# A change to a kernel

A Trainium2 kernel in Tile. Each change is traced through the code before it is run; then its result is given, and at the end why.

## The inputs

The reference program's inputs, by name, type and shape:

~~~text
L0_attn_hidden_states: float32 [1, 2048, 512]
L0_attn_q_w: float32 [512, 512]
L0_attn_q_b: float32 [512]
L0_attn_k_w: float32 [512, 512]
L0_attn_k_b: float32 [512]
L0_attn_v_w: float32 [512, 512]
L0_attn_v_b: float32 [512]
L0_attn_o_w: float32 [512, 512]
L0_attn_o_b: float32 [512]
L0_ffn_sw1: float32 [256, 512]
L0_ffn_swg: float32 [256, 512]
L0_ffn_sw2: float32 [512, 256]
L0_ffn_rw1: float32 [16, 256, 128]
L0_ffn_rwg: float32 [16, 256, 128]
L0_ffn_rw2: float32 [16, 128, 256]
L0_ffn_Wg: float32 [16, 512]
L0_ffn_Wdown: float32 [128, 512]
L0_ffn_Wup: float32 [512, 128]
L0_ffn_biases: float32 [16]
L1_attn_w_qkv: float32 [512, 1536]
L1_attn_w_out: float32 [512, 512]
L1_attn_q_gamma: float32 [32]
L1_attn_k_gamma: float32 [32]
L1_ffn_w_router: float32 [512]
L1_ffn_wq: float32 [512, 2048]
L1_ffn_bq: float32 [2048]
L1_ffn_wk: float32 [512, 1024]
L1_ffn_bk: float32 [1024]
L1_ffn_wv: float32 [512, 1024]
L1_ffn_bv: float32 [1024]
L1_ffn_wo: float32 [2048, 512]
L1_ffn_w_gate: float32 [512, 2048]
L1_ffn_w_up: float32 [512, 2048]
L1_ffn_w_down: float32 [2048, 512]
L1_ffn_ln1_w: float32 [512]
L1_ffn_ln2_w: float32 [512]
~~~

## The kernel

This version passes the check below. Parts that the changes do not touch are left out, as marked.

~~~python
import math
from contextlib import ExitStack
from itertools import chain
import numpy as np
import concourse.bass as bass
import concourse.tile as tile
from concourse import mybir
from concourse._compat import with_exitstack
from concourse.masks import make_block_diagonal, make_identity
F32 = mybir.dt.float32
BF16 = mybir.dt.bfloat16
AF = mybir.ActivationFunctionType
ALU = mybir.AluOpType
AX = mybir.AxisListType
PSUM = bass.MemoryType.PSUM
P = 128
T = 2048
NT = T // P
D = 512
NC = D // P
HEADS, HD = 16, 32
TB = 512
NTB = T // TB
E, TOPK, LAT, HID = 16, 8, 128, 256
WIN = 1024
NWB = WIN // P + 1
K2 = T // 8
NH2, NKV2, HD2 = 16, 8, 128
INTER = 2048
NEG = -1e30
LOW = -3e38
@with_exitstack
def two_layer_kernel(ctx: ExitStack, tc: tile.TileContext, a: dict, out: bass.AP):
    nc = tc.nc
    V, S, G, PE = nc.vector, nc.scalar, nc.gpsimd, nc.tensor
    cpool = ctx.enter_context(tc.tile_pool(name="consts", bufs=1))
    keep = ctx.enter_context(tc.tile_pool(name="keep", bufs=1))
    def const(shape, name, pool=cpool, dtype=F32):
        return pool.tile(shape, dtype, tag=name, name=name)
# ... lines 40 to 55 left out
    def load(eng, dst, src):
        eng.dma_start(out=dst, in_=src)
    def layernorm_stats(pool, dst, src, name):
        st = pool.tile([P, 6], F32, tag="bnst", name=name)
        V.bn_stats(out=st, in_=src)
        V.bn_aggr(out=dst, in_=st)
    def rsqrt_into(dst, var, eps, scale=1.0):
        S.activation(dst, var, AF.Sqrt, bias=eps, scale=scale)
        V.reciprocal(dst, dst)
    def normed(first, xr, pool):
        n = len(xr)
        mean = mv2[:, first : first + n, 0]
        rs = pool.tile([P, 4], F32, tag="rs2", name=f"rs2_{first}")
        sb = pool.tile([P, 2, 4], F32, tag="sb2", name=f"sb2_{first}")
# ... lines 70 to 72 left out
        for i, xt in enumerate(xr):
            t = first + i
            rows = slice(t * P, (t + 1) * P)
            xn = pool.tile([P, D], F32, tag="xn2", name=f"xn2_{t}")
            V.tensor_scalar(xn, xt, mv2[:, t, 0:1], rs[:, i : i + 1], ALU.subtract, ALU.mult)
            load(nc.sync, xn_d[rows, :], xn)
            sj = pool.tile([P, D], F32, tag="sj", name=f"sj_{t}", bufs=1)
# ... lines 80 to 86 left out
    def transpose4(pool, src_of, dst, name, copy, tag="tr"):
        tp = pool.tile([P, NC, P], F32, tag=tag, name=name)
        for c in range(NC):
            PE.transpose(tp[:, c, :], src_of(c), ident)
        copy(dst, tp)
    def vcopy(o, i):
        V.tensor_copy(o, i)
    def scopy(o, i):
        S.copy(o, i)
    wq_in = ExitStack()
    wq_pool = wq_in.enter_context(tc.tile_pool(name="wqp", bufs=1, side="right"))
# ... lines 98 to 100 left out
    with ExitStack() as l0:
        xp = xp_in.enter_context(tc.tile_pool(name="xp", bufs=1, side="right"))
        w0 = l0.enter_context(tc.tile_pool(name="w0", bufs=1))
        def weight(name, shape, src, pool=w0):
            t = const(shape, name, pool)
            load(nc.sync, t, src)
            return t
# ... lines 108 to 113 left out
        with ExitStack() as p1:
            w1 = p1.enter_context(tc.tile_pool(name="w1", bufs=1))
            wk1 = p1.enter_context(tc.tile_pool(name="wk1", bufs=2))
            ps_kv = p1.enter_context(tc.tile_pool(name="ps_kv", bufs=1, space=PSUM))
            ps1 = p1.enter_context(tc.tile_pool(name="ps1", bufs=2, space=PSUM))
            kc = "(c p) o -> p c o"
            x = {}
            def load_x(t):
                x[t] = wk1.tile([P, D], F32, tag="x", name=f"x_{t}", bufs=8)
                load(nc.sync, x[t], a["x"][t * P : (t + 1) * P, :])
# ... lines 124 to 154 left out
            def stats(lo, hi):
                for t in range(lo, hi):
                    layernorm_stats(wk1, mv[:, t, :], x[t], f"st_{t}")
                rsqrt_into(rstd[:, lo:hi], mv[:, lo:hi, 1], eps5)
            stats(0, 1)
            stats(1, 4)
            def gates(b):
                parts = ps1.tile([P, TB], F32, tag="mm", name=f"pgp_{b}")
                for c in range(NC):
                    PE.matmul(
                        parts[c * HD : (c + 1) * HD, :], WgT[:, c, :], xnT[b][:, c, :],
                        start=True, stop=True, skip_group_check=True,
                    )
                gp = wk1.tile([P, TB], F32, tag="gp", name=f"gp_{b}", bufs=1)
                scopy(gp, parts)
                pg = ps1.tile([P, 4, E], F32, tag="tr", name=f"pg_{b}")
                for i in range(4):
                    PE.matmul(
                        pg[:, i, :], gp[:, i * P : (i + 1) * P], fold, start=True, stop=True
                    )
                S.activation(prob[:, 4 * b : 4 * b + 4, :], pg, AF.Exp, scale=-1.0)
            def ranked(b):
# ... lines 177 to 179 left out
                sc = wk1.tile([P, 4, E], F32, tag="sc", name=f"sc_{b}", bufs=1)
                V.tensor_tensor(sc, pr, rb.unsqueeze(1).to_broadcast([P, 4, E]), ALU.add)
                for i in range(4):
                    other = sc[:, i, :].unsqueeze(1).to_broadcast([P, E, E])
                    own = sc[:, i, :].unsqueeze(2).to_broadcast([P, E, E])
                    gt = wk1.tile([P, E, E], F32, tag="gt", name=f"gt_{b}_{i}")
                    eq = wk1.tile([P, E, E], F32, tag="eq", name=f"eq_{b}_{i}")
                    V.tensor_tensor(gt, other, own, ALU.is_gt)
                    V.tensor_tensor(eq, other, own, ALU.is_equal)
                    V.tensor_tensor(eq, eq, tie, ALU.mult)
                    V.tensor_tensor(gt, gt, eq, ALU.add)
                    V.tensor_reduce(rank[:, 4 * b + i, :], gt, AX.X, ALU.add)
            gx = [ps_kv.tile([P, D], F32, tag=f"gx{g}", name=f"gx{g}") for g in range(NC)]
            def gathered(t, kk, xn):
                for g in range(NC):
                    PE.matmul(
                        gx[g], kk[:, g * P : (g + 1) * P], xn, start=t == 0, stop=t == NT - 1
                    )
            before = None
            for t in range(NT):
                tok = slice(t * P, (t + 1) * P)
                xt = xnT[t // 4][:, :, t % 4 * P : (t % 4 + 1) * P]
                if t % 4 == 0 and t + 4 < NT:
                    for u in range(t + 4, t + 8):
                        load_x(u)
# ... lines 205 to 225 left out
                xn = wk1.tile([P, D], F32, tag="xn", name=f"xn_{t}", bufs=3)
                V.tensor_scalar(
                    xn, x[t], mv[:, t, 0:1], rstd[:, t : t + 1], ALU.subtract, ALU.mult
                )
                G.tensor_tensor(x[t], x[t], ob, ALU.add)
# ... lines 231 to 234 left out
                pk = ps1.tile([P, D], F32, tag="mm", name=f"pk_{t}")
                for c in range(NC):
                    PE.matmul(pk, xt[:, c, :], k_wT[:, c, :], start=c == 0, stop=c == NC - 1)
                kk = wk1.tile([P, D], F32, tag="kk", name=f"kk_{t}")
                V.tensor_tensor(kk, pk, kb, ALU.add)
                ke = wk1.tile([P, D], F32, tag="ke", name=f"ke_{t}")
# ... lines 241 to 246 left out
                before = t, kk, xn
                if t % 4 == 3 and t < NT - 1:
                    gates(t // 4)
                    ranked(t // 4)
            gathered(*before)
            gs = []
            for g in range(NC):
                gs.append(wk1.tile([P, D], F32, tag="gs", name=f"gs_{g}", bufs=4))
                (vcopy if g % 2 else scopy)(gs[g], gx[g])
            gates(NTB - 1)
            def turned_g(g):
                gT = wk1.tile([P, NC, P], F32, tag="ke", name=f"gT_{g}")
                transpose4(
                    ps1, lambda c: gs[g][:, c * P : (c + 1) * P], gT, f"trg_{g}",
                    scopy,
                )
                return gT
            gT = turned_g(0)
            for g in range(NC):
                cols = slice(g * P, (g + 1) * P)
                this, gT = gT, turned_g(g + 1) if g < NC - 1 else None
                kv = ps1.tile([P, P + 1], F32, tag="mm", name=f"kv_{g}")
                for c in range(NC):
                    PE.matmul(
                        kv[:, 0:P], this[:, c, :], v_wT[:, c, cols], start=c == 0, stop=c == NC - 1
                    )
                PE.matmul(kv[:, P : P + 1], ksum[:, cols], ones, start=True, stop=True)
                ks = wk1.tile([P, 1], F32, tag="ks", name=f"ks_{g}")
                vcopy(ks, kv[:, P : P + 1])
                V.scalar_tensor_tensor(bd[:, g, :], vb[:, cols], ks, kv[:, 0:P], ALU.mult, ALU.add)
                V.tensor_tensor(bd[:, g, :], bd[:, g, :], bmask, ALU.mult)
                V.tensor_scalar_mul(bdz[:, g, :], bmask, ks)
            ranked(NTB - 1)
        with ExitStack() as p3:
            wk = p3.enter_context(tc.tile_pool(name="wk3", bufs=2, reuse_waits="tile"))
            ps_acc = p3.enter_context(
                tc.tile_pool(name="ps_acc", bufs=1, space=PSUM, reuse_waits="tile")
            )
            ps = p3.enter_context(tc.tile_pool(name="ps3", bufs=7, space=PSUM, reuse_waits="tile"))
            def mm(name):
                return ps.tile([P, TB], F32, tag="mm", name=name)
            def glu(pa, pg, dst, name):
                r = wk.tile([P, TB], F32, tag="r", name=f"r_{name}")
                S.activation(r, pg, AF.Relu)
                S.activation(r, r, AF.Square)
                V.tensor_tensor(dst, pa, r, ALU.mult)
            class Head:
                def __init__(self, b):
                    self.b = b
                    self.atT = wk.tile([P, NC, TB], F32, tag="atT", name=f"atT_{b}")
                    self.sh = wk.tile([P, 2, TB], F32, tag="sh", name=f"sh_{b}")
                def projected(self, g):
# ... lines 299 to 305 left out
                    qe = wk.tile([P, TB], F32, tag="qe", name=f"qe_{b}_{g}")
                    V.tensor_scalar(qe, pq, q_b[:, g : g + 1], 0.0, ALU.add, ALU.min)
                    qr = wk.tile([P, TB], F32, tag="qr", name=f"qr_{b}_{g}")
# ... lines 309 to 312 left out
                def divided(self, g, qe, qr):
                    b = self.b
                    pz = mm(f"pz_{b}_{g}")
                    PE.matmul(pz, bdz[:, g, :], qe, start=True, stop=True)
                    V.tensor_scalar_add(qr, pz, 1e-6)
                    V.reciprocal(qr, qr)
                    V.tensor_tensor(self.atT[:, g, :], qe, qr, ALU.mult)
                def latent(self):
                    b = self.b
                    pl = mm(f"pl_{b}")
                    for c in range(NC):
                        PE.matmul(
                            pl, WdT[:, c, :], xnT[b][:, c, :], start=c == 0, stop=c == NC - 1
                        )
                    self.xl = wk.tile([P, TB], F32, tag="xl", name=f"xl_{b}")
                    scopy(self.xl, pl)
                def shared(self, j):
                    b = self.b
                    hb = slice(j * P, (j + 1) * P)
                    pa, pg = mm(f"sa_{b}_{j}"), mm(f"sg_{b}_{j}")
                    for wT, pp in ((swgT, pg), (sw1T, pa)):
                        for c in range(NC):
                            PE.matmul(
                                pp, wT[:, c, hb], xnT[b][:, c, :],
                                start=c == 0, stop=c == NC - 1,
                            )
                    glu(pa, pg, self.sh[:, j, :], f"s{b}_{j}")
# ... lines 340 to 354 left out
            def expert_weights():
                V.scalar_tensor_tensor(prob, rank, TOPK - 0.5, prob, ALU.is_lt, ALU.mult)
                V.tensor_reduce(psm, prob, AX.X, ALU.add)
                V.reciprocal(psm, psm)
                V.scalar_tensor_tensor(
                    rank, prob, 2.5, psm.unsqueeze(2).to_broadcast([P, NT, E]), ALU.mult, ALU.mult
                )
                for q in range(NTB):
# ... lines 363 to 367 left out
                    ws = wk.tile([E, TB], F32, tag="xw", name=f"ws_{q}", bufs=3)
                    scopy(ws, wp)
                    load(nc.sync, w_d[:, q * TB : (q + 1) * TB], ws)
            def folded():
                for g in range(NC):
                    pb = mm(f"pb_{g}")
                    PE.transpose(pb[:, 0:P], bd[:, g, :], ident)
                    scopy(bd[:, g, :], pb[:, 0:P])
                for g in range(NC):
                    pw = mm(f"pw_{g}")
                    PE.matmul(pw, bd[:, g, :], o_wT[:, g, :], start=True, stop=True)
                    scopy(o_wT[:, g, :], pw)
            head = Head(0)
# ... lines 381 to 388 left out
            for b in range(NTB):
# ... lines 390 to 393 left out
                acc = ps_acc.tile([P, TB], F32, tag="acc", name=f"acc_{b}")
                late = []
                def gathered(behind):
                    while len(late) > behind:
                        e, j, h = late.pop(0)
                        PE.matmul(
                            acc, rw2T[:, j, e, :], h,
                            start=e == 0 and j == 0, stop=e == E - 1 and j == 1,
                        )
                for e in range(E):
                    xw = wk.tile([P, TB], F32, tag="xw", name=f"xw_{b}_{e}", bufs=3)
                    load(
                        nc.sync, xw, w_d[e : e + 1, b * TB : (b + 1) * TB].partition_broadcast(P)
                    )
                    V.tensor_tensor(xw, xw, xl, ALU.mult)
                    for j in range(2):
                        hb = slice(j * P, (j + 1) * P)
                        pg = mm(f"eg_{b}_{e}_{j}")
                        PE.matmul(pg, rwgT[:, e, hb], xl, start=True, stop=True)
                        pa = mm(f"ea_{b}_{e}_{j}")
                        PE.matmul(pa, rw1T[:, e, hb], xw, start=True, stop=True)
                        h = wk.tile([P, TB], F32, tag="h", name=f"h_{b}_{e}_{j}", bufs=4)
                        glu(pa, pg, h, f"e{b}_{e}_{j}")
# ... lines 417 to 421 left out
                accT = wk.tile([P, TB], F32, tag="accT", name=f"accT_{b}", bufs=1)
                scopy(accT, acc)
                if b == NTB - 1:
                    xp_in.close()
                    def pool(name, bufs):
                        return p4.enter_context(
                            tc.tile_pool(name=name, bufs=bufs, side="right", reuse_waits="tile")
                        )
                    w4, xq, xt4 = pool("w4", 1), pool("xq", 3), pool("xt4", 3)
                    xnq = {}
                    def load_xn(t):
                        xnq[t] = xq.tile([P, D], F32, tag="xn", name=f"xnq_{t}")
                        load(nc.sync, xnq[t], xn_d[t * P : (t + 1) * P, :])
                    def turned(t, pool, tag):
                        xn = xnq.pop(t)
                        if t + 2 < NT:
                            load_xn(t + 2)
                        xnt = xt4.tile([P, NC, P], F32, tag="xnt", name=f"xnt_{t}")
                        transpose4(
                            pool, lambda c: xn[:, c * P : (c + 1) * P], xnt, f"tr2_{t}", scopy, tag
                        )
                        return xnt
                    load_xn(0)
                    w_v = const([P, NC, D], "w_v", w4)
                    load(
                        nc.sync, w_v,
                        a["w_qkv"][:, 2 * D : 3 * D].rearrange("(c p) o -> p c o", p=P),
                    )
                    load_xn(1)
                xr = []
                for i in range(TB // P):
                    t = b * (TB // P) + i
                    xr.append(wk.tile([P, D], F32, tag="xr", name=f"xr_{t}", bufs=4))
                    load(nc.sync, xr[i], res_d[t * P : (t + 1) * P, :])
                for i in range(TB // P):
                    t = b * (TB // P) + i
                    tok = slice(i * P, (i + 1) * P)
                    if t == NT - 1:
                        xnt = turned(0, ps, "mm")
                    po = mm(f"po_{b}_{i}")
                    for g in range(NC):
                        PE.matmul(po, atT[:, g, tok], o_wT[:, g, :], start=g == 0, stop=False)
                    for j in range(2):
                        PE.matmul(po, sh[:, j, tok], sw2T[:, j, :], start=False, stop=False)
                    PE.matmul(po, accT[:, tok], WuT, start=False, stop=True)
                    V.tensor_tensor(xr[i], po, xr[i], ALU.add)
                    layernorm_stats(wk, mv2[:, t, :], xr[i], f"st2_{t}")
                    if b == NTB - 1:
                        normed(t, xr[i : i + 1], wk)
                if b < NTB - 1:
                    normed(b * (TB // P), xr, wk)
    l1 = ctx.enter_context(tc.tile_pool(name="l1", bufs=1, reuse_waits="tile"))
    ident_b = const([P, P], "ident_b", l1, BF16)
    G.tensor_copy(ident_b, ident)
    mask = const([P, 3, P], "mask", l1)
    maskT = const([P, 2, P], "maskT", l1)
    maskT_b = const([P, 2, P], "maskT_b", l1, BF16)
    mask_b = const([P, 3, P], "mask_b", l1, BF16)
    for m in (mask, maskT):
        G.memset(m, 0.0)
    for m, step, mult in (
        (mask[:, 0, :], 1, -1), (mask[:, 2, :], -1, 1), (maskT[:, 0, :], -1, 1), (maskT[:, 1, :], 1, -1)
    ):
        G.affine_select(
            out=m, in_=m, pattern=[[step, P]], compare_op=ALU.is_ge, fill=NEG, base=0,
            channel_multiplier=mult,
        )
    G.tensor_copy(mask_b, mask)
    G.tensor_copy(maskT_b, maskT)
    ones_b = const([P, P], "ones_b", l1, BF16)
    G.memset(ones_b, 1.0)
    ones_f = const([P, HD], "ones_f", l1)
    G.memset(ones_f, 1.0)
    idx = const([P, 2], "idx", l1, mybir.dt.int32)
    zero = const([P, 1], "zero", l1)
    listed = const([P, 2, 2], "listed", l1)
    xs = const([P, 2, D], "xs", l1)
    rope2 = const([P, 2, P], "rope2", l1)
    row_d = tc.dram_tile([P, NT], F32, name="row_d")
    v_d = tc.dram_tile([T, D], F32, name="v_d")
    list_d = [tc.dram_tile([K2 + T, 2], F32, name=f"list_d{n}") for n in range(4)]
    qkv = ctx.enter_context(tc.tile_pool(name="qkv", bufs=1, reuse_waits="tile"))
    qT = const([P, NC, T], "qT", qkv)
    kT = const([P, NC, T], "kT", qkv)
    negT = const([P, NC, T], "negT", qkv, BF16)
    parts, mxs, nms = [], [], []
    for n in range(2):
        pn = const([P, NC, 4, HD], f"parts{n}", l1, BF16)
        G.memset(pn, 0.0)
        parts.append(pn)
        mxs.append(const([P, NC, 4, 3], f"mx{n}", l1))
        nms.append(const([P, NC, 4, 2], f"nm{n}", l1))
    def maxima(i, ps_a):
        nb = min(i + 1, NWB)
        kb0 = i + 1 - nb
        nch = -(-nb // 4)
        mx, nm, pn = mxs[i % 2], nms[i % 2], parts[i % 2]
        for g in range(NC):
            lo = 0
            for c in range(nch):
                w = nb // nch + (c < nb % nch)
                ks = slice((kb0 + lo) * P, (kb0 + lo + w) * P)
                edge = nb == NWB and c == 0
                last = c == nch - 1
                pS = ps_a.tile([P, 4, 4 * P], F32, tag="a", name=f"pa_{i}_{g}_{c}")
                for h in range(4):
                    r = slice(h * HD, (h + 1) * HD)
                    PE.matmul(
                        pS[:, h, : w * P], qT[r, g, i * P : (i + 1) * P], kT[r, g, ks],
                        start=True, stop=not (edge or last),
                    )
                for h in range(4):
                    if edge:
                        PE.matmul(pS[:, h, 0:P], ident_b, mask_b[:, 0, :], start=False, stop=True)
                    if last:
                        PE.matmul(
                            pS[:, h, (w - 1) * P : w * P], ident_b, mask_b[:, 2, :],
                            start=False, stop=True,
                        )
                V.tensor_reduce(mx[:, g, :, c], pS[:, :, : w * P], AX.X, ALU.max)
                yield
                lo += w
        V.tensor_reduce(nm[:, :, :, 0], mx[:, :, :, :nch], AX.X, ALU.max, negate=True)
        V.tensor_reduce(pn[:, :, :, 0], nm[:, :, :, 0:1], AX.X, ALU.max)
        V.tensor_reduce(nm[:, :, :, 1], pn[:, :, :, 0:1], AX.X, ALU.max, negate=True)
        with nc.allow_low_precision(reason="the low part of a split in two"):
            V.tensor_reduce(pn[:, :, :, 1], nm, AX.X, ALU.add)
        def turn(pool, tag):
            tn = pool.tile([P, NC, P], BF16, tag=tag, name=f"tn_{i}")
            for g in range(NC):
                PE.transpose(tn[:, g, :], pn[:, g].rearrange("p h d -> p (h d)"), ident_b)
            scopy(negT[:, :, i * P : (i + 1) * P], tn)
        yield turn
    class Steps:
        def __init__(self, ps_a):
            self.ps_a, self.pool, self.tag, self.rate = ps_a, None, None, 0.0
            self.steps, self.now, self.owed, self.done, self.turn = iter(()), -1, 0.0, 0, None
        def place(self, pool, tag, rate):
            self.pool, self.tag, self.rate = pool, tag, rate
        def some(self, below=NT, weight=1.0):
            self.owed += self.rate * weight
            while self.owed >= 1.0 - 1e-6:
                if not self.one(below):
                    self.owed = 0.0
                else:
                    self.owed -= 1.0
        def one(self, below=NT):
            while self.now < below:
                step = next(self.steps, False)
                if step is None:
                    self.done += 1
                    self.turned()
                    return True
                if step is not False:
                    self.turned()
                    self.turn = step
                elif self.now + 1 >= below:
                    return False
                else:
                    self.now += 1
                    self.steps = maxima(self.now, self.ps_a)
            return False
        def turned(self):
            if self.turn is not None:
                self.turn(self.pool, self.tag)
                self.turn = None
        def rest(self):
            while self.one():
                pass
    def rows_of(j):
        return bass.IndirectOffsetOnAxis(ap=idx[:, j : j + 1], axis=0)
    def gather(dst, src, j):
        G.indirect_dma_start(out=dst, out_offset=None, in_=src[:, :], in_offset=rows_of(j))
    tight = dict(space=PSUM, reuse_waits="tile")
    NSTEPS = sum(NC * -(-min(i + 1, NWB) // 4) for i in range(NT))
    pa_in = ExitStack()
    ps_a = pa_in.enter_context(tc.tile_pool(name="ps_a", bufs=1, **tight))
    early = Steps(ps_a)
    with p4:
        wka, r5, wk = pool("wka", 2), pool("r5", 1), pool("wk4", 2)
        ps = p4.enter_context(tc.tile_pool(name="ps4", bufs=3, **tight))
        ps_t = p4.enter_context(tc.tile_pool(name="ps_t4", bufs=1, **tight))
        cosg = const([P, NT, 2, HD], "cosg", w4)
        sing = const([P, NT, 2, HD], "sing", w4)
        gam = const([P, 2, 2, HD], "gam", w4)
        HH = HD // 2
        for tab, src in ((cosg, "cos1"), (sing, "sin1")):
            load(S, tab[:, :, 0, :], a[src])
        for j, n in enumerate(("q_gamma", "k_gamma")):
            load(S, gam[:, 0, j, :], a[n].partition_broadcast(P))
            load(S, gam[:, 1, j, 0:HH], a[n][HH:HD].partition_broadcast(P))
            load(S, gam[:, 1, j, HH:HD], a[n][0:HH].partition_broadcast(P))
        V.tensor_scalar_mul(gam[:, :, 1, :], gam[:, :, 1, :], math.sqrt(HD))
        for h, tab in enumerate((cosg, sing)):
            for j in (1, 0):
                G.tensor_tensor(
                    tab[:, :, j, :], tab[:, :, 0, :],
                    gam[:, h, j].unsqueeze(1).to_broadcast([P, NT, HD]), ALU.mult,
                )
        def normed_qk(t, pp):
            qk = wk.tile([P, 2, HEADS, HD], F32, tag="qk", name=f"qk_{t}")
            t1 = wka.tile([P, 2, HEADS, HD], F32, tag="t1", name=f"t1_{t}")
            rr = wka.tile([P, 2, HEADS], F32, tag="rr", name=f"rr_{t}")
# ... lines 625 to 628 left out
            for j in range(2):
                V.tensor_tensor(
                    qk[:, j], pp[j].rearrange("p (h d) -> p h d", d=HD),
                    rr[:, j].unsqueeze(2).to_broadcast([P, HEADS, HD]), ALU.mult,
                )
            rope = V if t == NT - 1 else G
            rope.tensor_tensor(
                t1, qk, cosg[:, t].unsqueeze(2).to_broadcast([P, 2, HEADS, HD]), ALU.mult
            )
            t2 = wka.tile([P, 2, HEADS, HD], F32, tag="t2", name=f"t2_{t}")
            for lo, s0 in ((0, HH), (HH, 0)):
                rope.tensor_tensor(
                    t2[:, :, :, lo : lo + HH], qk[:, :, :, s0 : s0 + HH],
                    sing[:, t, :, lo : lo + HH].unsqueeze(2).to_broadcast([P, 2, HEADS, HH]),
                    ALU.mult,
                )
            rope.tensor_tensor(qk, t1, t2, ALU.add)
            return qk
        def turned_qk(t, qk, j):
            dst = (qT, kT)[j]
            transpose4(
                ps_t, lambda g: qk[:, j, 4 * g : 4 * g + 4, :].rearrange("p h d -> p (h d)"),
                dst[:, :, t * P : (t + 1) * P], f"trqk_{t}_{j}", scopy,
            )
        def routing():
            after = const([P, P], "after", r5)
            G.memset(after, 1.0)
            G.affine_select(
                out=after, in_=after, pattern=[[1, P]], compare_op=ALU.is_gt, fill=0.0,
                base=0, channel_multiplier=-1,
            )
            ones = const([P, P], "ones", r5)
            G.memset(ones, 1.0)
            tokc = const([P, NT, 2], "tokc", r5)
            G.iota(tokc[:, :, 0], pattern=[[P, NT]], base=0, channel_multiplier=1,
                   allow_small_or_imprecise_dtypes=True)
            G.tensor_copy(tokc[:, :, 1], score)
            empty = const([P, 2, 2], "empty", r5)
# ... lines 667 to 670 left out
            def small(name, n=NT, dtype=F32):
                return const([P, n], name, r5, dtype)
            STEPS = (512, 4, 1)
            steps = const([P, 3], "steps", r5)
            for k, step in enumerate(STEPS):
                G.iota(steps[:, k : k + 1], pattern=[[0, 1]], base=step, channel_multiplier=step,
                       allow_small_or_imprecise_dtypes=True)
            plain = small("plain")
            G.tensor_scalar_add(plain, score, 0.0)
# ... lines 680 to 692 left out
            def read(src, name):
                dst = wk.tile(src.shape, F32, tag="read", name=name)
                scopy(dst, src)
                return dst
            def largest(m, first, name):
                load(nc.sync, row_d, m)
                row = r5.tile([P, NT * P], F32, tag="row", name=f"row_{name}")
                load(nc.sync, row, row_d.rearrange("p t -> (p t)").partition_broadcast(P))
                base = small(f"base_{name}", 1)
                G.memset(base, float(first))
                for _ in range(4):
                    yield
                for k, step in enumerate(STEPS):
                    thr = wk.tile([P, 1], F32, tag="thr", name=f"thr_{name}{k}")
                    S.activation(thr, steps[:, k : k + 1], AF.Identity, bias=base)
                    ge = r5.tile([P, NT * P], BF16, tag="ge", name=f"ge_{name}{k}")
                    cnt = wk.tile([P, 1], F32, tag="cnt", name=f"cnt_{name}{k}")
                    V.tensor_scalar(ge, row, thr, None, ALU.is_ge, ALU.add, accum_out=cnt)
                    V.tensor_scalar(cnt, cnt, K2 - 0.5, None, ALU.is_ge)
                    yield
                    yield
                    pc = ps_t.tile([P, 1], F32, tag="tr", name=f"pc_{name}{k}")
                    PE.matmul(pc, ones, cnt, start=True, stop=True)
                    S.activation(base, pc, AF.Identity, bias=base, scale=float(step))
                    yield
                return base
            th = yield from largest(hi, -32768, "h")
            low, above = small("low"), small("above")
            G.tensor_scalar(low, hi, th, None, ALU.is_equal)
            G.tensor_tensor(low, low, lo, ALU.mult)
            G.tensor_scalar(above, hi, th, 1e6, ALU.is_gt, ALU.mult)
            G.tensor_tensor(low, above, low, ALU.add)
            tl = yield from largest(low, 1, "l")
# ... lines 726 to 728 left out
            def in_front(which, more, name):
# ... lines 730 to 739 left out
                pl = ps_t.tile([P, NT], F32, tag="tr", name=name)
                PE.matmul(pl, after, which, start=True, stop=False)
                PE.matmul(pl, ones, a_, start=False, stop=more is None)
                if more is not None:
                    PE.matmul(pl, ones, more.to_broadcast([P, NT]), start=False, stop=True)
                got = read(pl, name)
                yield
# ... lines 747 to 755 left out
            G.tensor_scalar(sel, pe, K2 - 0.5, None, ALU.is_lt)
            G.tensor_tensor(sel, sel, same, ALU.mult)
            G.tensor_tensor(sel, sel, above, ALU.add)
            pl = yield from in_front(sel, None, "place")
            pos = const([P, NT, 3], "pos", r5)
            G.tensor_scalar_add(pos[:, :, 1], tokc[:, :, 0], float(K2))
            G.tensor_tensor(pos[:, :, 2], pl, pos[:, :, 1], ALU.subtract)
            G.tensor_tensor(pos[:, :, 2], pos[:, :, 2], sel, ALU.mult)
            G.tensor_tensor(pos[:, :, 0], pos[:, :, 2], pos[:, :, 1], ALU.add)
            yield
            for n in range(4):
                place = wka.tile([P, 2 * HEADS], mybir.dt.int32, tag="rr", name=f"place_{n}")
# ... lines 768 to 774 left out
                for _ in range(4):
                    yield
            while len(gathering) < 1:
                yield
            lists = xt4.tile([P, 4, 2, 2], F32, tag="xnt", name="lists")
# ... lines 780 to 783 left out
            G.tensor_tensor(listed, lists[:, 0], lists[:, 2], ALU.add)
            while len(gathering) < 2:
                yield
            tok = xt4.tile([P, 2], F32, tag="xnt", name="tok")
            G.tensor_copy(tok, listed[:, :, 0])
            G.tensor_copy(idx, tok)
            for j in range(2):
                gather(xs[:, j, :], xn_d, j)
                gather(rope2[:, j, :], a["rope2"], j)
            while len(gathering) < 3:
                yield
            nil = xt4.tile([P, 1], F32, tag="xnt", name="nil")
# ... lines 796 to 801 left out
        for t in range(NT):
            pp = []
            for j in range(3):
                pj = ps.tile([P, D], F32, tag="pj", name=f"p{j}_{t}")
# ... lines 806 to 814 left out
                if t > 0:
                    next(route, None)
                if j == 0 and t < NT - 1:
                    next_xnt = turned(t + 1, ps_t, "tr")
                    if t + 1 in (NT - 5, NT - 2, NT - 1):
                        gathering.append(t)
                elif j > 0 and last_qk is not None:
                    turned_qk(t - 1, last_qk, j - 1)
                early.some(t if j == 2 else t - 1)
            xnt = next_xnt
            vt = wk.tile([P, D], F32, tag="vt", name=f"vt_{t}")
# ... lines 826 to 835 left out
    with ExitStack() as p5:
        f5 = p5.enter_context(tc.tile_pool(name="f5", bufs=1, side="right", reuse_waits="tile"))
        fw = p5.enter_context(tc.tile_pool(name="fw", bufs=5, side="right", reuse_waits="tile"))
        wk = p5.enter_context(tc.tile_pool(name="wk6", bufs=2, side="right", reuse_waits="tile"))
        ps = p5.enter_context(tc.tile_pool(name="ps6", bufs=4, **tight))
        late = early
        late.place(ps, "mm", (NSTEPS - late.done) / 182.0)
        def stream(src, name):
            t = fw.tile([P, NC, D], F32, tag="fw", name=name)
            load(nc.sync, t, src.rearrange("(c p) o -> p c o", p=P))
            return t
# ... lines 847 to 852 left out
        def rms_norm_T(src, which, name):
            hT = wk.tile([P, NC, K2], F32, tag="hT", name=f"hT_{name}", bufs=1)
            for j in range(2):
                ss = wk.tile([P, 1], F32, tag="ss", name=f"ss_{name}_{j}")
                h = wk.tile([P, D], F32, tag="qv", name=f"hn_{name}_{j}", bufs=1)
                S.activation(h, src[:, j, :], AF.Square, bias=zero, accum_out=ss)
                rsqrt_into(ss, ss, eps_d)
                V.tensor_scalar(h, src[:, j, :], ss, math.sqrt(D), ALU.mult, ALU.mult)
                tp = ps.tile([P, NC, P], F32, tag="mm", name=f"trh_{name}_{j}")
                for c in range(NC):
                    PE.transpose(tp[:, c, :], h[:, c * P : (c + 1) * P], ident)
                V.tensor_tensor(
                    hT[:, :, j * P : (j + 1) * P], tp,
                    lnw[:, which].unsqueeze(2).to_broadcast([P, NC, P]), ALU.mult,
                )
            return hT
        def project(hT, wt, j, bias, dst, name):
            pj = ps.tile([P, D], F32, tag="mm", name=name)
            for c in range(NC):
                PE.matmul(
                    pj, hT[:, c, j * P : (j + 1) * P], wt[:, c, :], start=c == 0, stop=c == NC - 1
                )
                if c % 2:
                    late.some(weight=1.7)
            V.tensor_tensor(dst, pj, bias, ALU.add)
        hT = rms_norm_T(xs, 0, "a")
        NHC = D // HD2
        HH2 = HD2 // 2
        def rope_project(w_in, b_in, ch, dst, name):
            cs = slice(ch * D, (ch + 1) * D)
            wt = stream(w_in[:, cs], f"{name}w_{ch}")
            bt = wk.tile([P, D], F32, tag="bt", name=f"{name}b_{ch}")
            load(nc.sync, bt, b_in[cs].partition_broadcast(P))
            for j in range(2):
                qv = wk.tile([P, NHC, HD2], F32, tag="qv", name=f"{name}v_{ch}_{j}", bufs=1)
# ... lines 888 to 890 left out
                r1 = wk.tile([P, NHC, HD2], F32, tag="r1", name=f"{name}r1_{ch}_{j}", bufs=2)
                r2 = wk.tile([P, NHC, HD2], F32, tag="r2", name=f"{name}r2_{ch}_{j}", bufs=1)
                half = [P, NHC, HH2]
                lo, hi = slice(0, HH2), slice(HH2, HD2)
                for s in (lo, hi):
                    G.tensor_tensor(r1[:, :, s], qv[:, :, s], cos.to_broadcast(half), ALU.mult)
                G.tensor_tensor(r2[:, :, lo], qv[:, :, hi], sin.to_broadcast(half), ALU.mult)
                G.tensor_tensor(r2[:, :, hi], qv[:, :, lo], sin.to_broadcast(half), ALU.mult)
                G.tensor_tensor(r1[:, :, lo], r1[:, :, lo], r2[:, :, lo], ALU.subtract)
                G.tensor_tensor(r1[:, :, hi], r1[:, :, hi], r2[:, :, hi], ALU.add)
# ... lines 901 to 905 left out
        def turn():
            if turning:
                turning.pop(0)()
        def rope_projected(*args):
            for later in rope_project(*args):
                turn()
                turning.append(later)
        for ch in range(NKV2 // NHC):
            rope_projected(a["wk"], a["bk"], ch, k2T[:, ch * NHC : (ch + 1) * NHC, :], "k2")
        def values():
            for ch in range(NKV2 * HD2 // D):
                cs = slice(ch * D, (ch + 1) * D)
                wt = stream(a["wv"][:, cs], f"v2w_{ch}")
                bt = wk.tile([P, D], F32, tag="bt", name=f"v2b_{ch}")
                load(nc.sync, bt, a["bv"][cs].partition_broadcast(P))
                for j in range(2):
                    project(hT, wt, j, bt, v2[:, j, cs], f"v2p_{ch}_{j}")
                    turn()
        oT = f5.tile([P, NH2, K2], F32, tag="big", name="oT")
        def queries(ch):
            q2T = wk.tile([P, NHC, K2], F32, tag="q2T", name=f"q2T_{ch}")
            rope_projected(a["wq"], a["bq"], ch, q2T, "q2")
            return q2T
        def attend(ch, q2T):
            rep = NH2 // NKV2
            probs = []
            for j in range(2):
                n = (j + 1) * P
                nm = f"{ch}_{j}"
                pr = wk.tile([P, NHC, K2], F32, tag="pr", name=f"pr_{nm}")
                mx = wk.tile([P, 2, NHC], F32, tag="mx2", name=f"mx2_{nm}")
                for h0 in range(0, NHC, 2):
                    pS = ps.tile([P, 2, K2], F32, tag="mm", name=f"s2_{nm}_{h0}")
                    for hh in range(2):
                        h = h0 + hh
                        PE.matmul(
                            pS[:, hh, :n], q2T[:, h, j * P : (j + 1) * P],
                            k2T[:, (ch * NHC + h) // rep, 0:n], start=True, stop=True,
                        )
                    V.scalar_tensor_tensor(
                        pr[:, h0 : h0 + 2, :n], pS[:, :, :n], 1.0 / math.sqrt(HD2),
                        mask[:, 2 - j : 3, :].rearrange("p b k -> p (b k)").unsqueeze(1)
                        .to_broadcast([P, 2, n]), ALU.mult, ALU.add,
                    )
                late.some(weight=0.9 * (j + 1))
                V.tensor_reduce(mx[:, 0, :], pr[:, :, :n], AX.X, ALU.max, negate=True)
                for hl in range(NHC):
                    S.activation(
# ... lines 954 to 963 left out
            for j in range(2):
                nm = f"{ch}_{j}"
                pT = []
                for b in range(j + 1):
                    pT.append(wk.tile([P, NHC, P], F32, tag="pT", name=f"pT_{nm}_{b}"))
# ... lines 969 to 973 left out
                po = ps.tile([P, NHC, P], F32, tag="mm", name=f"o2_{nm}")
# ... lines 975 to 986 left out
        def attended(ch):
            wt = stream(a["wo"][ch * D : (ch + 1) * D, :], f"wo_{ch}")
            for i in range(NC):
                h = ch * NC + i
                for j in range(2):
                    PE.matmul(
                        pa[j], oT[:, h, j * P : (j + 1) * P], wt[:, i, :],
                        start=h == 0, stop=h == NH2 - 1,
                    )
                late.some(weight=1.7)
# ... lines 997 to 1006 left out
        pa = [ps.tile([P, D], F32, tag="mm", name=f"pao_{j}") for j in range(2)]
# ... lines 1008 to 1015 left out
        NFC = INTER // D
        act = f5.tile([P, INTER // P, K2], F32, tag="big", name="act")
        for ch in range(NFC):
            cs = slice(ch * D, (ch + 1) * D)
            wg = stream(a["w_gate"][:, cs], f"wg_{ch}")
            wu = stream(a["w_up"][:, cs], f"wu_{ch}")
            for i in range(NC):
                fs = slice(i * P, (i + 1) * P)
                pg = ps.tile([P, K2], F32, tag="mm", name=f"mg_{ch}_{i}")
                for c in range(NC):
                    PE.matmul(pg, wg[:, c, fs], hT[:, c, :], start=c == 0, stop=c == NC - 1)
                late.some(weight=1.7)
                pu = ps.tile([P, K2], F32, tag="mm", name=f"mu_{ch}_{i}")
# ... lines 1029 to 1031 left out
                sg = wk.tile([P, K2], F32, tag="sg", name=f"sg_{ch}_{i}")
                S.activation(sg, pg, AF.Silu)
                V.tensor_tensor(act[:, ch * NC + i, :], pu, sg, ALU.mult)
        pm = [ps.tile([P, D], F32, tag="mm", name=f"pm_{j}") for j in range(2)]
        for ch in range(NFC):
# ... lines 1037 to 1046 left out
        gate = wk.tile([P, 2], F32, tag="sg", name="gate")
# ... lines 1048 to 1058 left out
    vo_pool = ctx.enter_context(
        tc.tile_pool(name="vo_pool", bufs=1, side="right", reuse_waits="tile")
# ... lines 1061 to 1069 left out
    pt = ctx.enter_context(tc.tile_pool(name="pt", bufs=8, reuse_waits="tile"))
    acc_pool = ctx.enter_context(tc.tile_pool(name="acc_pool", bufs=2, reuse_waits="tile"))
    wk = ctx.enter_context(tc.tile_pool(name="wk7", bufs=2, reuse_waits="tile"))
    ps_s = ctx.enter_context(tc.tile_pool(name="ps_s", bufs=3, **tight))
    ps_v = ctx.enter_context(tc.tile_pool(name="ps_v7", bufs=1, **tight))
    QT = 4
    def units(Q):
        one = [
            (kb, max(QT * Q, kb), min(QT * Q + QT - 1, kb + NWB - 1))
            for kb in range(max(0, QT * Q - NWB + 1), QT * Q + QT)
        ]
        whole = [[u] for u in one if u[2] - u[1] == QT - 1]
        part = [u for u in one if u[2] - u[1] < QT - 1]
        tails = [u for u in part if u[1] == QT * Q]
        heads = {u[1]: u for u in part if u[1] > QT * Q}
        both = [[u, heads.pop(u[2] + 1)] for u in tails]
        whole.sort(key=lambda u: (u[0][0] != QT * Q, u[0][0] + NWB - 1 == u[0][2]))
        return whole + both + [[u] for u in heads.values()]
    def probabilities(g, unit, name, base):
        q0, q1 = unit[0][1] * P, (unit[-1][2] + 1) * P
        n = q1 - q0
        pS = [
            ps_s.tile([P, 2, QT * P], F32, tag="s", name=f"ps_{name}_{hp}") for hp in range(2)
        ]
        for m, (kb, t0, t1) in enumerate(unit):
            for h in range(4):
                r = slice(h * HD, (h + 1) * HD)
                PE.matmul(
                    pS[h // 2][:, h % 2, t0 * P - q0 : (t1 + 1) * P - q0],
                    kT[r, g, kb * P : (kb + 1) * P], qT[r, g, t0 * P : (t1 + 1) * P],
                    start=m == 0, stop=False, skip_group_check=True,
                )
        edge = unit[0][2] == unit[0][0] + NWB - 1
        causal = unit[-1][1] == unit[-1][0]
        spots = []
        if edge and causal and len(unit) == 2:
            spots = [(unit[0][2], 0, 2)]
        else:
            spots += [(unit[0][2], 0, 1)] if edge else []
            spots += [(unit[-1][1], 1, 2)] if causal else []
        for h in range(4):
            r = slice(h * HD, h * HD + 2)
            PE.matmul(
                pS[h // 2][:, h % 2, :n], ones_b[r, :], negT[r, g, q0:q1], start=False,
                stop=not spots, skip_group_check=True,
            )
        for m, (tile_, m0, m1) in enumerate(spots):
            s = slice(tile_ * P - q0, tile_ * P - q0 + (m1 - m0) * P)
            for h in range(4):
                PE.matmul(
                    pS[h // 2][:, h % 2, s], ident_b,
                    maskT_b[:, m0:m1, :].rearrange("p m k -> p (m k)"), start=False,
                    stop=m == len(spots) - 1, skip_group_check=True,
                )
        got = []
        for hp in range(2):
            if base:
                pT = acc_pool.tile([P, 2, QT * P], F32, tag=f"acc{hp}", name=f"acc_{name}_{hp}")
            else:
                pT = pt.tile([P, 2, QT * P], F32, tag="pt", name=f"pt_{name}_{hp}")
            S.activation(pT[:, :, :n], pS[hp][:, :, :n], AF.Exp)
            got.append(pT)
        return got
    def output(i, aT, j0):
        rows = slice(i * P, (i + 1) * P)
        res = wk.tile([P, D], F32, tag="res", name=f"res_{i}")
        load(nc.sync, res, res_d[rows, :])
        po = ps_s.tile([P, D], F32, tag="s", name=f"po_{i}")
        for g in range(NC):
            PE.matmul(
                po, aT[:, g, j0 : j0 + P], w_out[:, g, :], start=g == 0, stop=g == NC - 1
            )
        o = wk.tile([P, D], F32, tag="o", name=f"o_{i}")
        V.tensor_tensor(o, po, res, ALU.add)
        load(nc.sync, out[rows, :], o)
    class Group:
        def __init__(self, Q, g, aT):
            self.Q, self.g, self.aT, self.us = Q, g, aT, units(Q)
            self.av = self.sm = None
            self.acc = []
        def summed(self, n):
            if (self.Q, self.g) == (NT // QT - 1, NC - 1) and n == len(self.us) - 2:
                return True
            return self.Q > 1 and n == len(self.us) - 1
        def values(self, n, got):
            Q, g, unit = self.Q, self.g, self.us[n]
            if n == 0:
                self.av = ps_v.tile([P, QT * P], F32, tag="av", name=f"av_{Q}_{g}")
            q0, o = unit[0][1] * P, QT * Q * P
            for kb, t0, t1 in unit:
                for h in range(4):
                    hs = slice((4 * g + h) * HD, (4 * g + h + 1) * HD)
                    PE.matmul(
                        self.av[h * HD : (h + 1) * HD, t0 * P - o : (t1 + 1) * P - o],
                        vs[kb // 4][:, kb % 4, hs], got[h // 2][:, h % 2, t0 * P - q0 : (t1 + 1) * P - q0],
                        start=n == 0, stop=n == len(self.us) - 1 and kb == unit[-1][0],
                        skip_group_check=True,
                    )
            if n == len(self.us) - 1:
                scopy(self.aT[:, g, :], self.av)
        def sums(self, got, q0, q1, last):
            first = self.sm is None
            if first:
                self.sm = ps_v.tile([P, QT * P], F32, tag="sm", name=f"sm_{self.Q}_{self.g}")
            for h in range(4):
                PE.matmul(
                    self.sm[h * HD : (h + 1) * HD, q0:q1], ones_f,
                    got[h // 2][:, h % 2, : q1 - q0], start=first, stop=last,
                    skip_group_check=True,
                )
        def gathered(self, n, got):
            unit, o = self.us[n], QT * self.Q * P
            q0, q1 = unit[0][1] * P - o, (unit[-1][2] + 1) * P - o
            if n == 0:
                self.acc = got
            elif self.summed(n):
                self.sums(got, q0, q1, False)
            else:
                eng = G if n % 2 else V
                for hp in range(2):
                    part = self.acc[hp][:, :, q0:q1]
                    eng.tensor_tensor(part, part, got[hp][:, :, : q1 - q0], ALU.add)
        def ending(self):
            Q, g, aT = self.Q, self.g, self.aT
            for _ in range(3):
                yield
            self.sums(self.acc, 0, QT * P, True)
            for j in range(QT):
                js = slice(j * P, (j + 1) * P)
                V.reciprocal(self.sm[:, js], self.sm[:, js])
                V.tensor_tensor(aT[:, g, js], aT[:, g, js], self.sm[:, js], ALU.mult)
                if j % 2:
                    yield
# ... lines 1203 to 1210 left out
    for Q, g in order:
        if g == 0:
            outputs[Q] = wk.tile([P, NC, QT * P], F32, tag="aT", name=f"aT_{Q}")
        group = Group(Q, g, outputs[Q])
        for n, unit in enumerate(group.us):
# ... lines 1216 to 1220 left out
            if pending is not None:
                pending[0].values(*pending[1:])
                pending[0].gathered(*pending[1:])
                if pending[1] == len(pending[0].us) - 1:
                    for _ in ending:
                        pass
# ... lines 1227 to 1235 left out
def _rope(n, dim):
    inv = (np.float32(1.0) / np.float32(10000.0) ** (np.arange(0, dim, 2, dtype=np.float32) / np.float32(dim))).astype(np.float32)
    ang = np.arange(n, dtype=np.float32)[:, None] * inv[None, :]
    return np.cos(ang).astype(np.float32), np.sin(ang).astype(np.float32)
def _layouts(inputs):
# ... lines 1241 to 1255 left out
    for n in ("ln1_w", "ln2_w"):
        d[n] = g[f1 + n].reshape(NC, P).T
    cos, sin = _rope(T, HD)
    d["cos1"] = np.concatenate([cos, cos], 1)
    d["sin1"] = np.concatenate([-sin, sin], 1)
    d["rope2"] = np.concatenate(_rope(T, HD2), 1)
    for n in ("cos1", "sin1"):
        d[n] = d[n].reshape(NT, P, HD).transpose(1, 0, 2)
    return {k: np.ascontiguousarray(w) for k, w in d.items()}
def kernel(**inputs):
    import concourse.bacc as bacc
    from concourse.bass_utils import run_bass_kernel_spmd
    nc = bacc.Bacc("TRN2", target_bir_lowering=False, num_devices=1)
    arrays, aps = {}, {}
    for name, w in _layouts(inputs).items():
        arrays[f"in_{name}"] = w
        aps[name] = nc.dram_tensor(
            f"in_{name}", w.shape, mybir.dt.from_np(w.dtype), kind="ExternalInput"
        ).ap()
    out = nc.dram_tensor("out_0", (T, D), F32, kind="ExternalOutput").ap()
# ... lines 1276 to 1280 left out
~~~

## The check

Each version is built for the chip and then run in the instruction-level simulator with its race detector on. The run must end, and the outputs must be finite and agree with the reference within bounds. A version can fail by a data race, a semaphore race, a deadlock, NaN or inf, wrong values, a read of memory that it has not written, or a refusal by the build. The simulator fills memory that was never written with NaN and refuses most reads of bytes that still belong to an earlier tile. Tile gives a tile its slot at its first write; tiles of one tag take their slots in the order in which the code first writes them, while other ready work may be reordered; a deadlock over slots is found when the kernel is built. The race detector takes semaphore waits and drains, with what follows from them, as order. Queue order serves between TensorE's matmuls and transposes, except in the row-tile case below; on another engine it does not order a compute instruction's write after an earlier compute instruction's read, whatever the distance. It also counts as data races, when nothing orders them, two engines on one PSUM bank and 32-partition quadrant, reads included; two matmuls from different row tiles of one tiling mode into one bank and quadrant; and two Pool instructions in which different Q7 cores both read or both write the same 16 partitions, the cores being counted from each operand's start partition. A wait on an engine's compute instruction covers its earlier compute instructions. Most reads of SBUF or PSUM bytes last written under another tensor's name are refused, padding included.

## Change 1, to the kernel above

~~~diff
--- before.py
+++ after.py
@@ -1115,12 +1115,14 @@
             )
         for m, (tile_, m0, m1) in enumerate(spots):
             s = slice(tile_ * P - q0, tile_ * P - q0 + (m1 - m0) * P)
-            for h in range(4):
-                PE.matmul(
-                    pS[h // 2][:, h % 2, s], ident_b,
-                    maskT_b[:, m0:m1, :].rearrange("p m k -> p (m k)"), start=False,
-                    stop=m == len(spots) - 1, skip_group_check=True,
-                )
+            for k in range(4):
+                for q in range(4):
+                    h, r = (q + k) % 4, slice(q * HD, (q + 1) * HD)
+                    PE.matmul(
+                        pS[h // 2][:, h % 2, s], ident_b[r, :],
+                        maskT_b[r, m0:m1, :].rearrange("p m k -> p (m k)"), start=False,
+                        stop=m == len(spots) - 1 and k == 3, skip_group_check=True,
+                    )
         got = []
         for hp in range(2):
             if base:
~~~

### Trace

1. The diff has one hunk, in the `spots` loop of `probabilities`. Four mask matmuls per spot, each with `ident_b` whole (128 rows) and `maskT_b[:, m0:m1, :]`, become sixteen. Each new one takes `ident_b[r, :]` and `maskT_b[r, m0:m1, :]` with `r = slice(q * HD, (q + 1) * HD)` and writes `pS[h // 2][:, h % 2, s]` with `h = (q + k) % 4`. `stop` gains `and k == 3`. Touched: the two `pS` tiles of tag "s" in `ps_s`, the constants `ident_b` and `maskT_b`. No tile, pool or tag is added.

2. Banks. `pS[hp]` is `[P, 2, QT * P]` fp32, that is 2 × 512 × 4 bytes = 4 KiB per partition, two banks. Head h owns one bank: h0 is bank 0 of `pS[0]`, h1 bank 1 of `pS[0]`, h2 bank 0 of `pS[1]`, h3 bank 1 of `pS[1]`. Call them B0 to B3. Every new matmul has a stationary of 32 rows by 128 columns, so its output covers all 128 partitions, all four quadrants of its bank.

3. Operands. Is each one legal? `ident_b[r, :]` and `maskT_b[r, ...]` are both bf16 in SBUF and both start at partition 32q, one of 0, 32, 64, 96. The Trainium skill, "TensorE: Matmul & The Clock Gate", states that the row tile position follows the start partition of the two operands, at those four values. Contraction is 32 on both sides. The moving size is `(m1 - m0) * P`, 128 or 256, within one bank and equal to the width of `s`. The operands are legal, and each new matmul is a 32-row tile at row q.

4. Writers. `G.tensor_copy(ident_b, ident)` and `G.tensor_copy(maskT_b, maskT)` write all 128 partitions under those names, long before `probabilities`. The slices read only written bytes.

5. Values. `ident_b[r, :].T @ maskT_b[r, ...]` puts mask rows 32q to 32q+31 on output partitions 32q to 32q+31 and zero on the rest; 0 × (-1e30) is finite. For bank h, trip k uses q = (h - k) mod 4:
 - B0: q = 0, 3, 2, 1
 - B1: q = 1, 0, 3, 2
 - B2: q = 2, 1, 0, 3
 - B3: q = 3, 2, 1, 0
 Each bank receives all four q once, so the sum equals the old full-identity product. Run in sequence, the values are unchanged.

6. Accumulation flags. All sixteen have `start=False`. The columns `s` lie inside `:n`, which the score matmul and the `ones_b[r, :]`, `negT[r, g, q0:q1]` matmul have already written on all quadrants, so the written-bits are set and the new matmuls add. In trip k = 3, h = 3, 0, 1, 2, so each bank gets one `stop` on its last write of the last spot. The flags are consistent.

7. Which unit first reaches the hunk? The lines building `order` are left out, so its first pair is not known; Q = 0 serves as a worked case. `units(0)`: kb = 0..3 gives (0,0,3), (1,1,3), (2,2,3), (3,3,3). `whole` is [(0,0,3)], `tails` is empty, `heads` holds the other three. For the first unit, `edge` is 3 == 0 + 8, false; `causal` is 0 == 0, true; `spots = [(0, 1, 2)]`, `s` = 0:128. For Q = 3, kb = 12 gives (12,12,15), sorted first by `u[0][0] != QT * Q`, also causal. In general kb = 4Q yields a whole causal unit placed first, so the hunk runs in the first unit of every group whatever `order` holds.

8. Row tiles before the hunk, in the passing code. The score matmul for head h uses `kT[r, g, ...]` with `r = slice(h * HD, (h + 1) * HD)`, row tile h into bank Bh. The `negT` matmul uses `r = slice(h * HD, h * HD + 2)`, again starting at 32h, into Bh. So every row-tiled write into Bh comes from row tile h. The old mask matmul used all 128 rows, a different tiling mode, which the check's rule on row tiles "of one tiling mode" does not cover. The passing code therefore never had two different 32-row tiles in one bank of one `pS` tile.

9. Row tiles after the change, in issue order:
 - k = 0: (q0→B0), (q1→B1), (q2→B2), (q3→B3). Row q equals h, the same tile as the preceding score and `negT` writes. Queue order serves here.
 - k = 1: (q0→B1), (q1→B2), (q2→B3), (q3→B0).
 - k = 2: (q0→B2), (q1→B3), (q2→B0), (q3→B1).
 - k = 3: (q0→B3), (q1→B0), (q2→B1), (q3→B2).
 Within one trip the four banks differ, which is what the rotation achieves. Across trips they do not: the first matmul of k = 1 writes B1, columns `s`, partitions 0 to 127, from row tile 0, while B1 was written from row tile 1 by the second matmul of k = 0, three instructions earlier, and by the score and `negT` matmuls of h = 1. Same bank, same quadrants, same columns, same 32-row mode, different row tile.

10. Does anything order that pair? The check gives queue order between TensorE instructions except across row tiles, so distance in the queue earns nothing. The Trainium skill, "PSUM — Partial Sum Buffer", states that different row tiles cannot access one bank at the same time, that software has to synchronise them, and that such writes were measured to raise the collision error at four or more fp32 columns; here there are 128 or 256. The order would need a semaphore wait or drain between k = 0 and k = 1. The hunk contains only matmuls. Tile gives two TensorE instructions on one bank of one tile queue order only and leaves row tiles there to the author.

11. Could a wait arrive indirectly? The k = 1 matmuls read `ident_b` and `maskT_b`, whose GpSimd writes finished before any `probabilities` matmul, so a wait on them says nothing about k = 0. The next cross-engine step, `S.activation(pT[:, :, :n], pS[hp][:, :, :n], AF.Exp)`, waits after the last mask matmul and orders only what follows it. A matmul of another group placed in between may wait on ScalarE or VectorE work, but work that follows k = 0 of this unit and precedes k = 1 does not exist, since nothing reads `pS` before k = 3 ends. The pair stays unordered on every schedule.

12. Remaining places. PSUM space is unchanged: `ps_s` holds 3 × 2 banks and `ps_v` holds "av" and "sm", 8 banks in all. Slot order for tag "s" is untouched, because the first writes are still the score matmuls; no cycle is added. The ScalarE read still depends on the last writer of each `pS` tile.

13. Weighing. Operands, written-bits, arithmetic and slots all close, so a refusal, NaN or wrong values in a sequential run are not expected. The one fault is certain and comes at the first causal unit: row tile 0 writing B1 at k = 1, q = 0, after row tile 1 wrote the same bank and quadrants with only queue order between them. The race detector should report it as a data race on a PSUM bank of `pS[0]`.

Verdict before the run: it fails with a data race (chance of passing: 5 in 100).

### Result

The version failed with a data race.

~~~text
PsumBankConflict: PSUM bank conflict (core 0): PE WRITE(ps_2_0_0_0_6921) and the earlier PE WRITE(ps_2_0_0_0_6921) both use PSUM bank 1, partitions 0-31, and nothing orders them: the earlier instruction is PE instruction #3239 and engine PE is only synchronized with PE instructions through #3223. PSUM collision: two Tensor Engine matmuls from different row tiles (stationary operands at SBUF partitions 32 and 0, tiling mode 32x128) write the same PSUM bank quadrant (partitions 0-127 and 0-127) without ordering. The PE array runs different row tiles of one tiling mode concurrently; on trn2 this is NRT error 1004 (PSUM_COLLISION) at 4 or more fp32 columns per matmul and silently wrong sums at 1-2 columns.
Prior Instruction I-6932 :  PE Matmult out=[dt.float32@ps_2_0_0_0_6921_set+512:[[1024, 128], [1, 128]]] in=[dt.bfloat16@maskT_b_3317_set+8320:[[256, 32], [1, 128]], dt.bfloat16@ident_b_3313_set+4096:[[128, 32], [1, 128]]] start_tensor_calc=False stop_tensor_calc=False tile_size=(32, 128) tile_position=(32, 0) ldweights=False 
Current Instruction I-6935 :  PE Matmult out=[dt.float32@ps_2_0_0_0_6921_set+512:[[1024, 128], [1, 128]]] in=[dt.bfloat16@maskT_b_3317_set+128:[[256, 32], [1, 128]], dt.bfloat16@ident_b_3313_set:[[128, 32], [1, 128]]] start_tensor_calc=False stop_tensor_calc=False tile_size=(32, 128) tile_position=(0, 0) ldweights=False 
~~~

## Trying a fix

Steps 9 and 10 found it: I-6932 (k = 0, q = 1, tile_position (32, 0)) and I-6935 (k = 1, q = 0, (0, 0)) write bank 1 of ps_2_0_0_0, and #3239 lies beyond synchronized #3223. A repair must keep each quadrant to one row tile within the mask's tiling mode.

~~~diff
--- before.py
+++ after.py
@@ -1120,7 +1120,7 @@
                     h, r = (q + k) % 4, slice(q * HD, (q + 1) * HD)
                     PE.matmul(
-                        pS[h // 2][:, h % 2, s], ident_b[r, :],
+                        pS[h // 2][r, h % 2, s], ident_b[r, r],
                         maskT_b[r, m0:m1, :].rearrange("p m k -> p (m k)"), start=False,
-                        stop=m == len(spots) - 1 and k == 3, skip_group_check=True,
+                        stop=m == len(spots) - 1, skip_group_check=True,
                     )
         got = []
~~~

Row tile q now writes only partitions 32q to 32q+31, where its identity block is nonzero, so the sums stay the same. Sixteen bank and quadrant pairs are each written once per spot, always by row tile q, and each needs its own `stop`. The risk is the earlier score and `negT` writes from row tile h: they use mode 32x128, the masks 32x32, and the rule names one mode. Slots and PSUM space do not change. Chance of passing: 84 in 100.

The patched version passed the check.

The run confirms that the check accepts `ident_b[r, r]` into `pS[h // 2][r, h % 2, s]`, also after score and `negT` writes from row tile h in mode 32x128; the patched version was not run on a chip. It cures the fault and keeps the rotation and the 32-row slices. "A repair must keep" is too strong, since a wait between trips would also order them. "each needs its own `stop`" is not proven: the two changed lines of the patch did not run apart.

## Why change 1 failed

The deciding rule is in the message and in the Trainium skill, "PSUM — Partial Sum Buffer", which agree: different row tiles of one tiling mode must not write one bank and quadrant at once, and software has to order them. Before the change the row-tiled writes into a `pS` bank all came from row tile h, and the mask matmul used all 128 rows.

The kernel would likely fail on a chip too: that page reports error 1004 from 4 fp32 columns, and these writes have 128 (not run on a chip).

The trace in hindsight. Step 9 decided it, by setting row tile 0 at k = 1 against row tile 1 at k = 0 in B1, and step 10 supplied the rule. Step 7 lacked the lines that build `order` and worked Q = 0 as a stand-in. The name `ps_2_0_0_0` makes Q = 2, g = 0, first unit, the likely place, and the `maskT_b` offset 128 confirms a causal spot with m0 = 1. The message bears step 11 out for the schedule that was built. Its "on every schedule" goes too far: other ready matmuls may be placed between the trips, and a wait that one of them carries could cover k = 0. The trace tabulated banks but did not use that block q of the identity is nonzero only on quadrant q, which step 5 had noted in effect and on which the patched version rests.

To carry over. When a matmul is split into row tiles that accumulate in PSUM, tabulate bank and output quadrant against operand start partition over the whole loop nest, not per inner trip. A quadrant of a bank that receives two row tiles of one tiling mode needs a wait or a drain that orders them, since TensorE queue order does not serve.
